# A change to a kernel

A Trainium2 kernel in raw Bass. Each change is traced through the code before it is run; then its result is given, and at the end why.

## The inputs

From the reference program:

~~~python
kernel_name = 'mk_decoder_postln_d1_seqx_r8_eb2bc0'
~~~

The reference program's inputs, by name, type and shape:

~~~text
x: float32 [2, 256, 512]
ctx_4096: float32 [2, 512, 512]
L0_attn_w_attn: float32 [512, 1536]
L0_attn_b_attn: float32 [1536]
L0_attn_w_proj: float32 [512, 512]
L0_attn_b_proj: float32 [512]
L0_xattn_Wq: float32 [512, 4096]
L0_xattn_Wk: float32 [512, 1024]
L0_xattn_Wv: float32 [512, 1024]
L0_xattn_Wo: float32 [4096, 512]
L0_xattn_q_norm_w: float32 [128]
L0_xattn_k_norm_w: float32 [128]
L0_ffn_up: float32 [16, 32, 128]
L0_ffn_down: float32 [16, 128, 32]
L0_ffn_perm: int32 [512]
~~~

## The kernel

This version passes the check below. Parts that the changes do not touch are left out, as marked.

~~~python
from contextlib import ExitStack
import concourse.bass as bass
from concourse import mybir
P = 128
ALU = mybir.AluOpType
ACT = mybir.ActivationFunctionType
AX = mybir.AxisListType
F32 = mybir.dt.float32
F32R = mybir.dt.float32r
I32 = mybir.dt.int32
B, S, D = 2, 256, 512
TOK = B * S
TT = TOK // P
KT = D // P
# ... lines 15 to 28 left out
FH, FD, FM = 16, 32, 128
HPT = P // FD
def three_passes(nc, out, a_hi, a_lo, b_hi, b_lo, first, last):
    nc.tensor.matmul(out, a_hi, b_hi, start=first, stop=False)
    nc.tensor.matmul(out, a_hi, b_lo, start=False, stop=False)
    return nc.tensor.matmul(out, a_lo, b_hi, start=False, stop=last)
def f32(ap):
    return ap.bitcast(F32)
# ... lines 37 to 39 left out
    def sb(self, name, shape, dt=F32):
        return self.ctx.enter_context(self.nc.sbuf_tensor(name, shape, dt))
    def sem(self, name):
        return self.ctx.enter_context(self.nc.semaphore(name))
# ... lines 44 to 48 left out
LN_ORDER = (0, 2, 1, 3)
def order_of_work():
    order = [("S", 0)]
    q, skipped = 0, set()
    for n in range(HB):
        if n + 1 < HB:
            order.append(("S", n + 1))
        if q not in skipped and (q % PARTS == 2 or q % (2 * PARTS) == PARTS + 4):
            skipped.add(q)
# ... lines 58 to 87 left out
def self_attention_and_keys(nc, d, k):
    with ExitStack() as ctx:
# ... lines 90 to 96 left out
        qT = t.sb("qT", [P, KT, TOK])
        kT_even = t.sb("kT_even", [P, KT, TOK])
        kT_odd = t.sb("kT_odd", [P, KT, TOK])
# ... lines 100 to 131 left out
        x, bank, ident = k.x, k.bank, k.ident
# ... lines 133 to 148 left out
        y_ps, y_sum, y_stats, y_mv = t.sem("y_ps1"), t.sem("y_sum1"), t.sem("y_stats1"), t.sem("y_mv1")
# ... lines 150 to 165 left out
        def tokens(j):
            return slice(j * P, (j + 1) * P)
# ... lines 168 to 218 left out
        def _(pool):
            nc.gpsimd.memset(ident[:], 0.0).then_inc(const, 1)
# ... lines 221 to 224 left out
            nc.gpsimd.affine_select(out=ident[:], in_=ident[:], compare_op=ALU.not_equal, fill=1.0, base=0,
# ... lines 226 to 229 left out
            def late_lo(p):
                for i in range(KT):
                    pool.wait_ge(w_his, KT * p + i + 1)
                    hi, lo = split_of(p, i)
                    nc.gpsimd.tensor_tensor(lo, w_raw[:, i, :], f32(hi), ALU.subtract).then_inc(late_los, 1)
# ... lines 235 to 243 left out
            for what, a in ORDER:
# ... lines 245 to 251 left out
                elif what == "Y":
                    done = LN_ORDER.index(a) + 1
                    pool.wait_ge(var_made, done)
# ... lines 255 to 257 left out
        def _(act):
            def weights_hi(p, i):
                act.wait_ge(w_in[i], 16 * (p + 1))
                nc.scalar.activation(split_of(p, i)[0], w_raw[:, i, :], ACT.Copy).then_inc(w_his, 1)
            def context_hi(n):
                act.wait_ge(ct_ps, n + 1)
                nc.scalar.activation(cT_hi[:, n % 2, :, :], bank[:, TRANSPOSED, :].rearrange("p (k t) -> p k t", k=KT),
                                     ACT.Copy).then_inc(ct_hi, 1)
# ... lines 266 to 272 left out
            def part(n, r):
                if r in (2, 4):
                    g = r // 2 - 1
                    w = slice(GH * g, GH * (g + 1))
                    if n >= 1:
# ... lines 278 to 280 left out
                        nc.scalar.activation(kT_st[:, (n - 1) % 2, w, :].rearrange("p h e -> p (h e)"),
                                             bank[:, TRANSPOSED, :], ACT.Copy, scale=nw[:]).then_inc(kt_out, 1)
                    if n < ROWS:
# ... lines 284 to 286 left out
                        nc.scalar.activation(k_raw[:, w, :].rearrange("p h e -> p (h e)"), bank[:, GROUP + g, :], ACT.Copy)\
# ... lines 288 to 294 left out
            for j in range(TT):
                act.wait_ge(xt_ps, j + 1)
                nc.scalar.activation(xT_hi[:, :, tokens(j)], bank[:, j, :].rearrange("p (k t) -> p k t", k=KT), ACT.Copy)\
# ... lines 298 to 301 left out
            nc.scalar.activation(cols[:], bank[:, 7, 0:2 * KT + 2], ACT.Copy).then_inc(col_out, 1)
# ... lines 303 to 315 left out
            for i in range(TT):
                act.wait_ge(v_ps, i + 1)
                nc.scalar.activation(v[:, i, :], bank[:, 4 + i, :], ACT.Copy).then_inc(v_out, 1)
            context_hi(0)
            act.wait_ge(nw_made, 1)
            for what, a in ORDER:
# ... lines 322 to 328 left out
                elif what == "AT":
                    done = LN_ORDER.index(a) + 1
                    act.wait_ge(at_ps, done)
                    nc.scalar.activation(xT_hi[:, :, tokens(a)], bank[:, a, :].rearrange("p (k t) -> p k t", k=KT), ACT.Copy)\
                        .then_inc(at_hi, 1)
                elif what == "XT":
                    done = LN_ORDER.index(a) + 1
                    act.wait_ge(x1t_ps, done)
                    nc.scalar.activation(xT_hi[:, :, tokens(a)], bank[:, a, :].rearrange("p (k t) -> p k t", k=KT), ACT.Copy)\
                        .then_inc(x1t_hi, 1)
                elif what == "WQ":
                    act.wait_ge(y_ps, TT)
                    for i in range(KT):
                        weights_hi(8, i)
                elif what == "Q":
                    act.wait_ge(q_ps, a + 1)
                    nc.scalar.activation(k.q[:, a, :], bank[:, a, :], ACT.Copy).then_inc(q_rows_out, 1)
        @block.vector
        def _(dve):
# ... lines 348 to 353 left out
            nc.vector.tensor_scalar(odd[:], even[:], -1.0, 1.0, ALU.mult, ALU.add).then_inc(mask, 1)
            def early_lo(p, i):
                dve.wait_ge(w_his, KT * p + i + 1)
                nc.vector.tensor_tensor(w_lo[:, SLOT[p], i, :], w_raw[:, i, :], f32(w_hi[:, SLOT[p], i, :]),
                                        ALU.subtract).then_inc(w_los, 1)
            def context_lo(n):
                dve.wait_ge(ct_hi, n + 1)
                nc.vector.tensor_tensor(cT_lo[:, n % 2, :, :], bank[:, TRANSPOSED, :].rearrange("p (k t) -> p k t", k=KT),
                                        f32(cT_hi[:, n % 2, :, :]), ALU.subtract).then_inc(ct_lo, 1)
            def softmax_shift(n):
# ... lines 364 to 366 left out
                for qt, (a, e, rel0) in enumerate(((0, P, P), (P, 3 * P, 0))):
                    nc.vector.tensor_tensor_reduce(out=s_sb[:, n % 2, a:e], in0=bank[:, n % 2, a:e],
                                                   in1=bias[:, h % 2, rel0:S], scale=1.0, scalar=-3e38,
                                                   op0=ALU.add, op1=ALU.max,
# ... lines 371 to 381 left out
            def take_attention(m):
                w = slice(PER_TILE * m, PER_TILE * (m + 1))
# ... lines 384 to 397 left out
            def part(n, r):
# ... lines 399 to 402 left out
                if r in (3, 5):
                    g = r // 2 - 1
                    dve.wait_ge(ksq_made, 2 * n + g + 1)
                    nc.vector.tensor_reduce(k_ss[:, GH * g:GH * (g + 1)], k_sq[:], AX.X, ALU.add).then_inc(kss_made, 1)
                if r == 5:
                    dve.wait_ge(kss_made, 2 * n + 2)
                    nc.vector.tensor_scalar(k_ms[:], k_ss[:], 1.0 / HD, RMS_EPS, ALU.mult, ALU.add).then_inc(kms_made, 1)
# ... lines 410 to 419 left out
            for j in range(TT):
                dve.wait_ge(xt_hi, j + 1)
                nc.vector.tensor_tensor(xT_lo[:, :, tokens(j)], bank[:, j, :].rearrange("p (k t) -> p k t", k=KT),
                                        f32(xT_hi[:, :, tokens(j)]), ALU.subtract).then_inc(xt_lo, 1)
# ... lines 424 to 432 left out
            for m in range(KT):
                dve.wait_ge(qk_ps, KT + m + 1)
                for dst, keep in ((kT_even, even), (kT_odd, odd)):
                    nc.vector.tensor_scalar(dst[:, m, :], bank[:, 4 + m, :], cols[:, KT + m:KT + m + 1],
                                            keep[:], ALU.add, ALU.mult).then_inc(k_out, 1)
            context_lo(0)
            for what, a in vector_order(ORDER):
# ... lines 440 to 447 left out
                elif what == "AT":
                    done = LN_ORDER.index(a) + 1
                    dve.wait_ge(at_hi, done)
                    nc.vector.tensor_tensor(xT_lo[:, :, tokens(a)], bank[:, a, :].rearrange("p (k t) -> p k t", k=KT),
                                            f32(xT_hi[:, :, tokens(a)]), ALU.subtract).then_inc(at_lo, 1)
                elif what == "Y":
                    done = LN_ORDER.index(a) + 1
                    dve.wait_ge(y_ps, done)
                    nc.vector.tensor_tensor(x[:, a, :], bank[:, a, :], x[:, a, :], ALU.add).then_inc(y_sum, 1)
                    dve.wait_ge(y_sum, done)
                    nc.vector.bn_stats(stats[:, a, :], x[:, a, :]).then_inc(y_stats, 1)
                    dve.wait_ge(y_stats, done)
                    nc.vector.bn_aggr(mv[:, a, :], stats[:, a, :]).then_inc(y_mv, 1)
                    dve.wait_ge(y_mv, done)
                    nc.vector.tensor_scalar(var[:, a:a + 1], mv[:, a, 1:2], LN_EPS, None, ALU.add).then_inc(var_made, 1)
                elif what == "LN":
                    dve.wait_ge(rstd_made, LN_ORDER.index(a) + 1)
                    nc.vector.tensor_scalar(x[:, a, :], x[:, a, :], mv[:, a, 0:1], rstd[:, a:a + 1],
                                            ALU.subtract, ALU.mult).then_inc(x1_made, 1)
                elif what == "XT":
                    done = LN_ORDER.index(a) + 1
                    dve.wait_ge(x1t_hi, done)
                    nc.vector.tensor_tensor(xT_lo[:, :, tokens(a)], bank[:, a, :].rearrange("p (k t) -> p k t", k=KT),
                                            f32(xT_hi[:, :, tokens(a)]), ALU.subtract).then_inc(x1t_lo, 1)
                elif what == "WQ":
                    for i in range(KT):
                        dve.wait_ge(w_his, KT * 8 + i + 1)
                        nc.vector.tensor_tensor(k.wq_lo[:, i, :], w_raw[:, i, :], f32(k.wq_hi[:, i, :]), ALU.subtract)\
                            .then_inc(wq_los, 1)
                elif what == "Q" and a < TT - 1:
                    dve.wait_ge(q_rows_out, a + 1)
                    for g in range(GRP):
                        w = slice(g * HD, (g + 1) * HD)
                        nc.vector.tensor_tensor_reduce(out=k.q_sq[:, a, w], in0=bank[:, a, w], in1=k.q[:, a, w],
                                                       scale=1.0, scalar=0.0, op0=ALU.mult, op1=ALU.add,
# ... lines 483 to 485 left out
        def _(pe):
            pe.wait_ge(const, 5)
            for j in range(TT):
                pe.wait_ge(x_in[j], 16)
                for i in range(KT):
                    last = nc.tensor.transpose(bank[:, j, tokens(i)], x[:, j, i * P:(i + 1) * P], ident[:])
                last.then_inc(xt_ps, 1)
            pe.wait_ge(xt_lo, TT)
            for m in range(2 * KT):
                if m == 1:
                    pe.wait_ge(bias_in, 64)
                    nc.tensor.transpose(bank[:, 7, 0:2 * KT + 2], col_rows[:], ident[0:2 * KT + 2, 0:2 * KT + 2])\
# ... lines 498 to 527 left out
            def transposes(n):
# ... lines 529 to 531 left out
                for j in range(3):
                    last = nc.tensor.transpose(bank[:, 2 + n % 2, tokens(j)], s_sb[:, n % 2, tokens(j)], ident[:])
                last.then_inc(pt_ps, 1)
            def weigh_values(n):
                h, b = pairs[n]
                w = slice(h * SA_DIM, (h + 1) * SA_DIM)
# ... lines 538 to 545 left out
            def context_transposes(n):
# ... lines 547 to 549 left out
                for i in range(KT):
                    last = nc.tensor.transpose(bank[:, TRANSPOSED, tokens(i)], c_raw[:, n % 2, tokens(i)], ident[:])
                last.then_inc(ct_ps, 1)
            def key_transposes(n, g):
# ... lines 554 to 557 left out
                for h in range(GH):
                    last = nc.tensor.transpose(bank[:, TRANSPOSED, tokens(h)], k_nrm[:, GH * g + h, :], ident[:])
# ... lines 560 to 592 left out
            for what, a in ORDER:
# ... lines 594 to 601 left out
                elif what == "AT":
                    pe.wait_ge(att_out, KT)
                    pe.wait_ge(pt_out, HB)
                    for i in range(KT):
                        last = nc.tensor.transpose(bank[:, a, tokens(i)], att[:, a, i * P:(i + 1) * P], ident[:])
                    last.then_inc(at_ps, 1)
                elif what == "Y":
# ... lines 609 to 615 left out
                    last.then_inc(y_ps, 1)
                elif what == "XT":
                    pe.wait_ge(x1_made, LN_ORDER.index(a) + 1)
                    for i in range(KT):
                        last = nc.tensor.transpose(bank[:, a, tokens(i)], x[:, a, i * P:(i + 1) * P], ident[:])
# ... lines 621 to 642 left out
class Turn:
    BEFORE = 2
    EACH = UNITS * KTL + 2 * TT + TT
    def __init__(self, i, first=False, more=True, ahead=True):
        self.i, self.first, self.more, self.ahead = i, first, more, ahead
        begin, shift = (self.BEFORE, 0) if first else (self.BEFORE - 2 + self.EACH * i, self.BEFORE - 2)
        shift = self.BEFORE if first else shift
        self.use, self.bank = {}, {}
# ... lines 651 to 659 left out
    def fillers(self, s):
        kept = []
        for f in (FILLERS if self.more else LAST_FILLERS)[s]:
            from_before = s == 0 and f is not None and f[0] == "W"
            of_next = f is not None and (f[0] == "Q" or s == 2 and f[0] == "QT")
            kept.append(None if from_before and self.first or of_next and not self.more else f)
# ... lines 666 to 688 left out
def cross_attention(nc, d, k):
    with ExitStack() as ctx:
# ... lines 691 to 702 left out
        qT_hi = t.sb("qT_hi", [P, GRP, TOK], F32R)
        qT_lo = t.sb("qT_lo", [P, GRP, TOK], F32R)
# ... lines 705 to 711 left out
        oT_hi = t.sb("oT_hi", [P, GRP, TOK], F32R)
        oT_lo = t.sb("oT_lo", [P, GRP, TOK], F32R)
        x, bank, ident = k.x, k.bank, k.ident
# ... lines 715 to 739 left out
        def turns(eng, body):
            body(Turn(0, first=True))
# ... lines 742 to 751 left out
        def column(u, j):
            g, tt = tile_of(u, j)
            return slice(tt * GRP + g, tt * GRP + g + 1)
        def columns(b):
            return slice(2 * b * GRP, 2 * (b + 1) * GRP)
# ... lines 757 to 806 left out
        def _(pool):
# ... lines 808 to 814 left out
            def split(hi, lo, raw, count, done):
                nc.gpsimd.tensor_scalar(hi, raw, 1.0, 1.0, ALU.mult, ALU.mult).then_inc(piece_hi, 1)
                pool.wait_ge(piece_hi, count + 1)
                nc.gpsimd.tensor_tensor(lo, raw, f32(hi), ALU.subtract).then_inc(done, 1)
            def keys(b, piece, i, count):
                w = slice(piece * HALF, (piece + 1) * HALF)
                wait_alone(k_in[b], 16 * i + 16)
                split(k_hi[:, b, w], k_lo[:, b, w], k_raw[b][:, w], count, k_split)
            def values(b, piece, i, count):
                w = slice(piece * HALF, (piece + 1) * HALF)
# ... lines 825 to 851 left out
            def body(turn):
# ... lines 853 to 857 left out
                if not turn.first:
# ... lines 859 to 862 left out
                if not turn.first:
# ... lines 864 to 902 left out
            for i in range(KT):
                nc.gpsimd.tensor_scalar(k.gather[:, i, :], perm_row, index_col[:, i:i + 1], None, ALU.is_equal)\
                    .then_inc(matrix_made, 1)
                nc.gpsimd.tensor_scalar(k.scatter[:, i, :], index_row, perm_cols[:, i:i + 1], None, ALU.is_equal)\
# ... lines 907 to 912 left out
        def _(act):
            def take_queries(tt, use, at):
                act.wait_ge(ring_full, use + 1)
                nc.scalar.activation(q[:, tt, :], bank[:, at, :], ACT.Copy).then_inc(q_out, 1)
            def split_queries(tt, use, at):
                act.wait_ge(ring_full, use + 1)
                nc.scalar.activation(qT_hi[:, :, tt * P:(tt + 1) * P], bank[:, at, :].rearrange("p (g t) -> p g t", g=GRP),
                                     ACT.Copy).then_inc(qt_his, 1)
# ... lines 921 to 929 left out
            for p in range(2):
                w = slice(p * HALF, (p + 1) * HALF)
                nc.scalar.activation(k_hi[:, 0, w], k_raw[0][:, w], ACT.Copy).then_inc(first_hi, 1)
            for j in range(UT):
                exponentials(j, 0, j, 2 * j)
            def body(turn):
                i = turn.i
                for s in range(UNITS):
                    for what, a in turn.scalar_order(s):
                        if what == "E":
                            exponentials(TILES * i + UT * (s + 1) + a, (s + 1) % UNITS, a, 2 * (a % 2))
                        elif what == "T":
                            act.wait_ge(ring_full, turn.use[s, what, a] + 1)
                            nc.scalar.activation(pT_hi[:, a, :], bank[:, turn.bank[s, what, a], :], ACT.Copy)\
# ... lines 944 to 948 left out
                        elif what == "O":
                            act.wait_ge(o_full, UNITS * i + s + 1)
                            g, rows = 2 * (s % 2), slice(s // 2 * S, (s // 2 + 1) * S)
                            nc.scalar.activation(oT_hi[:, g:g + 2, rows], bank[:, 7, :].rearrange("p (g t) -> p g t", g=2),
                                                 ACT.Copy).then_inc(o_his, 1)
            turns(act, body)
        @block.vector
        def _(dve):
            nc.vector.memset(flag[:], 0.0).then_inc(begun, 1)
            def sum_squares(tt, i, use, at):
                dve.wait_ge(q_out, TT * i + tt + 1 - TT)
                for g in range(GRP):
                    w = slice(g * HD, (g + 1) * HD)
                    nc.vector.tensor_tensor_reduce(out=q_sq[:, tt, w], in0=bank[:, at, w], in1=q[:, tt, w],
                                                   scale=1.0, scalar=0.0, op0=ALU.mult, op1=ALU.add,
                                                   accum_out=q_ss[:, tt * GRP + g:tt * GRP + g + 1])\
                        .then_inc(ring_out if g == GRP - 1 else ss_part, 1)
                if tt % 2:
                    dve.wait_ge(ss_part, (GRP - 1) * (TT * i + tt + 1 - TT))
                    dve.wait_ge(ring_out, use + 1)
                    nc.vector.tensor_scalar(q_ms[:, columns(tt // 2)], q_ss[:, columns(tt // 2)], 1.0 / HD, RMS_EPS,
                                            ALU.mult, ALU.add).then_inc(ms_made, 1)
# ... lines 971 to 975 left out
            def split_queries(tt, i, at):
                dve.wait_ge(qt_his, TT * i + tt + 1)
                w = slice(tt * P, (tt + 1) * P)
                nc.vector.tensor_tensor(qT_lo[:, :, w], bank[:, at, :].rearrange("p (g t) -> p g t", g=GRP),
                                        f32(qT_hi[:, :, w]), ALU.subtract).then_inc(ring_out, 1)
# ... lines 981 to 992 left out
            def add_output(tt, use, at):
                dve.wait_ge(ring_full, use + 1)
                nc.vector.tensor_tensor(x[:, tt, :], bank[:, at, :], x[:, tt, :], ALU.add).then_inc(ring_out, 1)
            for g in range(GRP):
                w = slice(g * HD, (g + 1) * HD)
                nc.vector.tensor_tensor_reduce(out=q_sq[:, TT - 1, w], in0=q[:, TT - 1, w], in1=q[:, TT - 1, w],
                                               scale=1.0, scalar=0.0, op0=ALU.mult, op1=ALU.add,
# ... lines 1000 to 1002 left out
            nc.vector.tensor_scalar(q_ms[:], q_ss[:], 1.0 / HD, RMS_EPS, ALU.mult, ALU.add).then_inc(first_ms, 1)
            for tt in range(2):
                split_queries(tt, 0, first_bank(tt))
            for p in range(2):
                w = slice(p * HALF, (p + 1) * HALF)
                dve.wait_ge(first_hi, p + 1)
                nc.vector.tensor_tensor(k_lo[:, 0, w], k_raw[0][:, w], f32(k_hi[:, 0, w]), ALU.subtract)\
                    .then_inc(k_split, 1)
            def statistics(i):
# ... lines 1012 to 1015 left out
                nc.vector.tensor_scalar(k.var[:, i:i + 1], k.mv[:, 0, i, 1:2], LN_EPS, None, ALU.add).then_inc(var_made, 1)
            def normalise(i):
                dve.wait_ge(rstd_made, i + 1)
                nc.vector.tensor_scalar(x[:, i, :], x[:, i, :], k.mv[:, 0, i, 0:1], k.rstd[:, i:i + 1],
                                        ALU.subtract, ALU.mult).then_inc(x2_made, 1)
# ... lines 1021 to 1028 left out
            def body(turn):
                i = turn.i
                for s in range(UNITS):
                    u, n = (s + 1) % UNITS, TILES * i + UT * (s + 1)
                    for what, a in turn.vector_order(s):
# ... lines 1034 to 1037 left out
                        elif what == "T":
                            dve.wait_ge(pt_his, KTL * (UNITS * i + s) + a + 1)
                            nc.vector.tensor_tensor(pT_lo[:, a, :], bank[:, turn.bank[s, what, a], :],
                                                    f32(pT_hi[:, a, :]), ALU.subtract).then_inc(ring_out, 1)
# ... lines 1042 to 1047 left out
                        elif what == "O":
                            dve.wait_ge(o_his, UNITS * i + s + 1)
                            g, rows = 2 * (s % 2), slice(s // 2 * S, (s // 2 + 1) * S)
                            nc.vector.tensor_tensor(oT_lo[:, g:g + 2, rows],
                                                    bank[:, 7, :].rearrange("p (g t) -> p g t", g=2),
                                                    f32(oT_hi[:, g:g + 2, rows]), ALU.subtract).then_inc(o_out, 1)
                    if s == 0 and not turn.first:
# ... lines 1055 to 1069 left out
        def _(pe):
            def ring_free(use):
                pe.wait_ge(ring_out, use - RING + 1)
            def queries(tt, use, at):
                ring_free(use)
                for m in range(KT):
                    w = slice(tt * P, (tt + 1) * P)
# ... lines 1077 to 1079 left out
            def transposed_queries(tt, i, use, at, first=False):
                if not first:
                    pe.wait_ge(q_out, TT * i + tt + 1 - TT)
                if not (first and use < RING):
                    ring_free(use)
                for g in range(GRP):
                    last = nc.tensor.transpose(bank[:, at, g * P:(g + 1) * P], q[:, tt, g * HD:(g + 1) * HD], ident[:])
                last.then_inc(ring_full, 1)
            def scores(n, u, j, at, early=False):
                g, tt = tile_of(u, j)
                b, w = u // 2, slice(tt * P, (tt + 1) * P)
                if not early:
                    pe.wait_ge(exp_made, n - 1)
                for a_hi, k_part, start, stop in ((qT_hi, k_hi, True, False), (qT_hi, k_lo, False, False),
                                                  (qT_lo, k_hi, False, True)):
                    for c in range(2):
                        last = nc.tensor.matmul(bank[:, at + c, 0:HALF], a_hi[:, g, w],
                                                k_part[:, b, c * HALF:(c + 1) * HALF], start=start, stop=stop)
                last.then_inc(s_full, 1)
            def output(tt, i, use, at):
                pe.wait_ge(o_out, UNITS * i + 2 * (tt // 2) + 2)
                w = slice(tt * P, (tt + 1) * P)
                ring_free(use)
                for g in range(GRP):
                    last = three_passes(nc, bank[:, at, :], oT_hi[:, g, w], oT_lo[:, g, w],
                                        wo_hi[:, g, :], wo_lo[:, g, :], g == 0, g == GRP - 1)
                last.then_inc(ring_full, 1)
            for tt in range(2):
                transposed_queries(tt, 0, tt, first_bank(tt), first=True)
            pe.wait_ge(ring_out, Turn.BEFORE)
            pe.wait_ge(k_split, 2)
            for j in range(UT):
                scores(j, 0, j, 2 * j, early=True)
            def body(turn):
                i = turn.i
                for s in range(UNITS):
                    u, b = (s + 1) % UNITS, s // 2
                    for what, a in turn.tensor_order(s):
                        use, at = turn.use.get((s, what, a)), turn.bank.get((s, what, a))
                        if what == "S":
                            if a == 0 and s == 1:
                                pe.wait_ge(k_split, PIECE * i + 4)
                                pe.wait_ge(ring_out, turn.use[0, "QT", 3] + 1)
                            if a == 0 and s == 3:
                                pe.wait_ge(k_split, PIECE * i + 6)
                                pe.wait_ge(ring_out, turn.use[2, "QT", 1] + 1)
                            scores(TILES * i + UT * (s + 1) + a, u, a, 2 * (a % 2))
                        elif what == "T":
                            if not (turn.first and use < RING):
                                ring_free(use)
                            for j in range(UT):
                                if a == 0 and turn.first and s == 0 and j == 0:
                                    pe.wait_ge(prob_made, UT)
                                elif a == 0:
                                    pe.wait_ge(prob_made, TILES * i + UT * s + j + 1)
                                last = nc.tensor.transpose(bank[:, at, j * P:(j + 1) * P],
                                                           prob[:, UT * (s % 2) + j, a * P:(a + 1) * P], ident[:])
                            last.then_inc(ring_full, 1)
                        elif what == "O":
                            if a == 0:
                                if not (turn.first and s == 0):
                                    pe.wait_ge(o_out, UNITS * i + s)
                                pe.wait_ge(v_split, PIECE * i + 2 * b + 2)
                            pe.wait_ge(ring_out, turn.use[s, "T", a] + 1)
                            w = slice(a * HD, (a + 1) * HD)
                            last = three_passes(nc, bank[:, 7, :], v_hi[:, b, w], v_lo[:, b, w],
                                                pT_hi[:, a, :], pT_lo[:, a, :], a == 0, a == KTL - 1)
                            if a == KTL - 1:
                                last.then_inc(o_full, 1)
                        elif what == "Q":
                            if a == 0:
                                pe.wait_ge(wq_split, PIECE * i + PIECE)
                            queries(a, use, at)
                        elif what == "QT":
                            transposed_queries(a, i if s == 0 else i + 1, use, at, turn.first and s == 0)
                        elif what == "W" and s < 2:
                            output(a, i - 1, use, at)
                        elif what == "W":
                            if a == 0:
                                pe.wait_ge(wo_split, PIECE * i + PIECE)
                            output(a, i, use, at)
                if not turn.more:
                    for r in range(2):
                        output(2 + r, i, turn.end + r, last_banks[r])
            turns(pe, body)
def feed_forward(nc, d, k):
    with ExitStack() as ctx:
        t = Tensors(nc, ctx)
        up = t.sb("up_w", [P, FH // HPT, FM])
        up_hi = t.sb("up_hi", [P, FH // HPT, FM], F32R)
        up_lo = t.sb("up_lo", [P, FH // HPT, FM], F32R)
        down = t.sb("down_w", [P, FH // HPT, HPT, FD])
        xT_hi = t.sb("x2T_hi", [P, KT, TOK], F32R)
# ... lines 1173 to 1179 stand in the diff
        up_in, down_in, out_stored = t.sem("up_in"), t.sem("down_in"), t.sem("out_stored")
        up_his, up_los = t.sem("up_his"), t.sem("up_los")
        y_sum, y_stats, y_mv = t.sem("y_sum2"), t.sem("y_stats2"), t.sem("y_mv2")
        var_made, rstd_made, ln_made = t.sem("var_made2"), t.sem("rstd_made2"), t.sem("ln_made2")
        x2_made = t.sem("x2_rest_made")
        xt_ps, xt_hi, xt_lo = t.sem("x2t_ps"), t.sem("x2t_hi"), t.sem("x2t_lo")
# ... lines 1186 to 1191 stand in the diff
        @block.sync
        def _(sp):
            sp.dma_start(up[:], d["up"].rearrange("(t q) e m -> (q e) t m", q=HPT)).then_inc(up_in, 16)
            sp.dma_start(down[:].rearrange("p t q e -> p (t q) e"), d["down"].rearrange("h m e -> m h e"))\
                .then_inc(down_in, 16)
            for i in range(TT):
                sp.wait_ge(ln_made, i + 1)
                sp.dma_start(d["out"].rearrange("b s d -> (b s) d")[tokens(i), :], x[:, i, :])\
                    .then_inc(out_stored, 16)
            sp.wait_ge(out_stored, 16 * TT)
        @block.gpsimd
        def _(pool):
            pool.wait_ge(up_in, 16)
            nc.gpsimd.tensor_scalar(up_hi[:], up[:], 1.0, 1.0, ALU.mult, ALU.mult).then_inc(up_his, 1)
            pool.wait_ge(up_his, 1)
            nc.gpsimd.tensor_tensor(up_lo[:], up[:], f32(up_hi[:]), ALU.subtract).then_inc(up_los, 1)
            for i in range(TT):
                pool.wait_ge(var_made, i + 1)
                nc.gpsimd.tensor_tensor(k.rstd[:, TT + i:TT + i + 1], k.var[:, TT + i:TT + i + 1], k.minus_half[:, 0:1], ALU.pow)\
# ... lines 1211 to 1216 stand in the diff
                    .then_inc(xt_hi, 1)
# ... lines 1218 to 1239 stand in the diff
                nc.vector.bn_stats(k.stats[:, i, :], x[:, i, :]).then_inc(y_stats, 1)
                dve.wait_ge(y_stats, i + 1)
                nc.vector.bn_aggr(k.mv[:, 1, i, :], k.stats[:, i, :]).then_inc(y_mv, 1)
                dve.wait_ge(y_mv, i + 1)
                nc.vector.tensor_scalar(k.var[:, TT + i:TT + i + 1], k.mv[:, 1, i, 1:2], LN_EPS, None, ALU.add)\
                    .then_inc(var_made, 1)
            def normalise(i):
                dve.wait_ge(rstd_made, i + 1)
                nc.vector.tensor_scalar(x[:, i, :], x[:, i, :], k.mv[:, 1, i, 0:1], k.rstd[:, TT + i:TT + i + 1],
                                        ALU.subtract, ALU.mult).then_inc(ln_made, 1)
            for i in (2, 3):
                nc.vector.tensor_scalar(x[:, i, :], x[:, i, :], k.mv[:, 0, i, 0:1], k.rstd[:, i:i + 1],
                                        ALU.subtract, ALU.mult).then_inc(x2_made, 1)
            for j in range(TT):
                dve.wait_ge(xt_hi, j + 1)
                nc.vector.tensor_tensor(xT_lo[:, :, tokens(j)], bank[:, j, :].rearrange("p (k t) -> p k t", k=KT),
                                        f32(xT_hi[:, :, tokens(j)]), ALU.subtract).then_inc(xt_lo, 1)
# ... lines 1257 to 1272 stand in the diff
                    normalise(i - 1)
            normalise(TT - 1)
        @block.tensor
        def _(pe):
            for j in range(TT):
                if j >= 2:
                    pe.wait_ge(x2_made, j - 1)
                for i in range(KT):
                    last = nc.tensor.transpose(bank[:, j, tokens(i)], x[:, j, i * P:(i + 1) * P], ident[:])
                last.then_inc(xt_ps, 1)
            def permute(i, b):
                w = slice(b * S, (b + 1) * S)
                for j in range(KT):
                    nc.tensor.matmul(bank[:, 4 + i, w], gather[:, j, tokens(i)], xT_hi[:, j, w], start=j == 0, stop=False)
                    last = nc.tensor.matmul(bank[:, 4 + i, w], gather[:, j, tokens(i)], xT_lo[:, j, w], start=False,
                                            stop=j == KT - 1)
# ... lines 1289 to 1332 stand in the diff
    with ExitStack() as ctx:
        t = Tensors(nc, ctx)
        k = Kept()
        k.x = t.sb("x_rows", [P, TT, D])
        k.x1_hi = t.sb("x1_hi", [P, KT, TOK], F32R)
        k.x1_lo = t.sb("x1_lo", [P, KT, TOK], F32R)
        k.wq_raw = t.sb("wq_raw", [P, KT, D])
        k.wq_hi = t.sb("wq_hi", [P, KT, D], F32R)
        k.wq_lo = t.sb("wq_lo", [P, KT, D], F32R)
        k.q = t.sb("q_rows", [P, TT, D])
        k.q_sq = t.sb("q_sq", [P, TT, D])
        k.k_raw0 = t.sb("xk_raw0", [P, KEYS])
        k.k_in = [t.sem("xk_in0"), t.sem("xk_in1")]
        k.q_ss = t.sb("q_ss", [P, TT * GRP])
        k.q_ms = t.sb("q_ms", [P, TT * GRP])
        k.q_inv = t.sb("q_inv", [P, TT * GRP])
        k.q_rms = t.sb("q_rms", [P, TT * GRP])
        k.minus_half = t.sb("minus_half", [P, TT * GRP])
        k.stats = t.sb("stats", [P, TT, 6])
        k.mv = t.sb("mv", [P, 2, TT, 2])
        k.var = t.sb("var", [P, 2 * TT])
        k.rstd = t.sb("rstd", [P, 2 * TT])
        k.gather = k.wq_hi
        k.scatter = k.wq_lo
        k.ident = t.sb("ident", [P, P])
        k.bank = ctx.enter_context(nc.psum_tensor("bank", [P, 8, 512], F32))
        k.kT_dram = nc.dram_tensor("kT_by_head", [KVH, HD, B * KEYS], F32, kind="Internal").ap()
        k.v_dram = nc.dram_tensor("v_by_head", [KVH, P, B * KEYS], F32, kind="Internal").ap()
        self_attention_and_keys(nc, d, k)
        cross_attention(nc, d, k)
        feed_forward(nc, d, k)
_INS = {"x": "x", "ctx": "ctx_4096", "w_attn": "L0_attn_w_attn", "b_attn": "L0_attn_b_attn",
        "w_proj": "L0_attn_w_proj", "b_proj": "L0_attn_b_proj", "Wq": "L0_xattn_Wq", "Wk": "L0_xattn_Wk",
        "Wv": "L0_xattn_Wv", "Wo": "L0_xattn_Wo", "q_norm": "L0_xattn_q_norm_w", "k_norm": "L0_xattn_k_norm_w",
        "up": "L0_ffn_up", "down": "L0_ffn_down", "perm": "L0_ffn_perm"}
def kernel(**inputs):
    import numpy as np
    import concourse.bacc as bacc
    from concourse.bass_utils import run_bass_kernel_spmd
    nc = bacc.Bacc("TRN2", target_bir_lowering=False, num_devices=1)
    arrays, d = {}, {}
    for name, given in _INS.items():
        a = np.ascontiguousarray(inputs[given])
        arrays[f"in_{name}"] = a
        d[name] = nc.dram_tensor(f"in_{name}", a.shape, mybir.dt.from_np(a.dtype), kind="ExternalInput").ap()
    d["out"] = nc.dram_tensor("out", (B, S, D), F32, kind="ExternalOutput").ap()
    build(nc, d)
    return run_bass_kernel_spmd(nc, [arrays], core_ids=[0]).results[0]["out"]
~~~

## The check

Each version is built for the chip and then run in the instruction-level simulator with its race detector on. The run must end, and the outputs must be finite and agree with the reference within bounds. A version can fail by a data race, a semaphore race, a deadlock, NaN or inf, wrong values, a read of memory that it has not written, or a refusal by the build. The simulator fills memory that was never written with NaN and refuses most reads of bytes that still belong to an earlier tile.

## Change 1, to the kernel above

~~~diff
--- before.py
+++ after.py
@@ -1173,7 +1173,8 @@
         xT_lo = t.sb("x2T_lo", [P, KT, TOK], F32R)
         tT_hi = t.sb("tT_hi", [P, KT, TOK], F32R)
         tT_lo = t.sb("tT_lo", [P, KT, TOK], F32R)
-        hid = t.sb("hid", [P, 2, HPT, TOK])
+        hid = t.sb("hid", [P, KT, HPT, TOK])
+        warm = t.sb("gelu_warm", [P, 1])
         yT_hi = t.sb("yT_hi", [P, KT, TOK], F32R)
         yT_lo = t.sb("yT_lo", [P, KT, TOK], F32R)
         x, bank, ident, gather, scatter = k.x, k.bank, k.ident, k.gather, k.scatter
@@ -1186,6 +1187,9 @@
         t_ps, t_hi, t_lo = t.sem("t_ps"), t.sem("t_hi"), t.sem("t_lo")
         h_ps, h_out = t.sem("h_ps"), t.sem("h_out")
         y_ps, y_hi, y_lo, z_ps = t.sem("y_ps2"), t.sem("y_hi2"), t.sem("y_lo2"), t.sem("z_ps")
+        warm_done, last_y_hi = t.sem("gelu_warm_done"), t.sem("last_y_hi")
+        Y_BANK = (4, 0, 1, 4)
+        Z_BANK = (2, 3, 5, 6)
         block = ctx.enter_context(nc.Block())
         def tokens(j):
             return slice(j * P, (j + 1) * P)
@@ -1211,6 +1215,7 @@
                     .then_inc(rstd_made, 1)
         @block.scalar
         def _(act):
+            nc.scalar.activation(warm[:], ident[:, 0:1], ACT.Gelu).then_inc(warm_done, 1)
             for j in range(TT):
                 act.wait_ge(xt_ps, j + 1)
                 nc.scalar.activation(xT_hi[:, :, tokens(j)], bank[:, j, :].rearrange("p (k t) -> p k t", k=KT), ACT.Copy)\
@@ -1218,22 +1223,16 @@
             def permuted_hi(i):
                 act.wait_ge(t_ps, i + 1)
                 nc.scalar.activation(tT_hi[:, i, :], bank[:, 4 + i, :], ACT.Copy).then_inc(t_hi, 1)
-            def result_hi(i):
-                act.wait_ge(y_ps, i + 1)
-                nc.scalar.activation(yT_hi[:, i, :], bank[:, 4 + i, :], ACT.Copy).then_inc(y_hi, 1)
             def gelus(i):
                 for r in range(HPT):
-                    if r == 0 and i >= 2:
-                        act.wait_ge(y_ps, i - 1)
                     act.wait_ge(h_ps, HPT * i + r + 1)
-                    nc.scalar.activation(hid[:, i % 2, r, :], bank[:, r, :], ACT.Gelu).then_inc(h_out, 1)
+                    nc.scalar.activation(hid[:, i, r, :], bank[:, 4 * (i % 2) + r, :], ACT.Gelu).then_inc(h_out, 1)
             for i in range(KT):
                 permuted_hi(i)
             for i in range(KT):
                 gelus(i)
-                if i > 0:
-                    result_hi(i - 1)
-            result_hi(KT - 1)
+            act.wait_ge(y_ps, KT)
+            nc.scalar.activation(yT_hi[:, KT - 1, :], bank[:, Y_BANK[KT - 1], :], ACT.Copy).then_inc(last_y_hi, 1)
         @block.vector
         def _(dve):
             def statistics(i):
@@ -1257,16 +1256,22 @@
             def permuted_lo(i):
                 dve.wait_ge(t_hi, i + 1)
                 nc.vector.tensor_tensor(tT_lo[:, i, :], bank[:, 4 + i, :], f32(tT_hi[:, i, :]), ALU.subtract).then_inc(t_lo, 1)
-            def result_lo(i):
-                dve.wait_ge(y_hi, i + 1)
-                nc.vector.tensor_tensor(yT_lo[:, i, :], bank[:, 4 + i, :], f32(yT_hi[:, i, :]), ALU.subtract).then_inc(y_lo, 1)
+            def result_split(i):
+                if i < KT - 1:
+                    dve.wait_ge(y_ps, i + 1)
+                    nc.vector.tensor_copy(yT_hi[:, i, :], bank[:, Y_BANK[i], :]).then_inc(y_hi, 1)
+                    dve.wait_ge(y_hi, i + 1)
+                else:
+                    dve.wait_ge(last_y_hi, 1)
+                nc.vector.tensor_tensor(yT_lo[:, i, :], bank[:, Y_BANK[i], :], f32(yT_hi[:, i, :]), ALU.subtract)\
+                    .then_inc(y_lo, 1)
             for i in range(KT):
                 permuted_lo(i)
             for i in range(KT):
-                result_lo(i)
+                result_split(i)
             for i in range(TT):
                 dve.wait_ge(z_ps, i + 1)
-                nc.vector.tensor_tensor(x[:, i, :], bank[:, i, :], x[:, i, :], ALU.add).then_inc(y_sum, 1)
+                nc.vector.tensor_tensor(x[:, i, :], bank[:, Z_BANK[i], :], x[:, i, :], ALU.add).then_inc(y_sum, 1)
                 dve.wait_ge(y_sum, i + 1)
                 statistics(i)
                 if i > 0:
@@ -1289,44 +1294,58 @@
                 if b == B - 1:
                     last.then_inc(t_ps, 1)
             def up_products(i):
-                pe.wait_ge(t_lo, i + 1)
                 if i == 0:
+                    pe.wait_ge(t_lo, 1)
                     pe.wait_ge(up_los, 1)
+                elif i == 1:
+                    pe.wait_ge(t_lo, KT)
                 else:
-                    pe.wait_ge(h_out, HPT * i)
+                    pe.wait_ge(h_out, HPT * (i - 1))
+                if i == 3:
+                    pe.wait_ge(y_lo, 1)
                 for weights, rows, first, last in ((up_hi, tT_hi, True, False), (up_lo, tT_hi, False, False),
                                                    (up_hi, tT_lo, False, True)):
                     for r in range(HPT):
                         q = slice(FD * r, FD * (r + 1))
-                        done = nc.tensor.matmul(bank[:, r, :], weights[q, i, :], rows[q, i, :], start=first, stop=last)
+                        done = nc.tensor.matmul(bank[:, 4 * (i % 2) + r, :], weights[q, i, :], rows[q, i, :], start=first,
+                                                stop=last)
                         if last:
                             done.then_inc(h_ps, 1)
             def down_products(i):
                 if i == 0:
                     pe.wait_ge(down_in, 16)
-                pe.wait_ge(h_out, HPT * (i + 1))
+                pe.wait_ge(h_out, min(HPT * KT, HPT * (i + 1) + (1 if i < 2 else 0)))
                 for r in range(HPT):
-                    last = nc.tensor.matmul(bank[FD * r:FD * (r + 1), 4 + i, :], down[:, i, r, :], hid[:, i % 2, r, :],
+                    last = nc.tensor.matmul(bank[FD * r:FD * (r + 1), Y_BANK[i], :], down[:, i, r, :], hid[:, i, r, :],
                                             start=True, stop=True)
                 last.then_inc(y_ps, 1)
+            def scatter_group(i, js):
+                pe.wait_ge(y_lo, i + 1)
+                for j in js:
+                    w = slice(j * P, (j + 1) * P)
+                    nc.tensor.matmul(bank[:, Z_BANK[j], :], yT_hi[:, i, w], scatter[:, i, :], start=i == 0, stop=False)
+                    last = nc.tensor.matmul(bank[:, Z_BANK[j], :], yT_lo[:, i, w], scatter[:, i, :], start=False,
+                                            stop=i == KT - 1)
+                    if i == KT - 1:
+                        last.then_inc(z_ps, 1)
             for b in range(B):
                 pe.wait_ge(xt_lo, S // P * (b + 1))
                 for i in range(KT):
                     permute(i, b)
-            for i in range(KT):
-                up_products(i)
-                if i > 0:
-                    down_products(i - 1)
-            down_products(KT - 1)
-            for j in range(TT):
-                w = slice(j * P, (j + 1) * P)
-                for i in range(KT):
-                    if j == 0:
-                        pe.wait_ge(y_lo, i + 1)
-                    nc.tensor.matmul(bank[:, j, :], yT_hi[:, i, w], scatter[:, i, :], start=i == 0, stop=False)
-                    last = nc.tensor.matmul(bank[:, j, :], yT_lo[:, i, w], scatter[:, i, :], start=False,
-                                            stop=i == KT - 1)
-                last.then_inc(z_ps, 1)
+            up_products(0)
+            up_products(1)
+            up_products(2)
+            down_products(0)
+            up_products(3)
+            down_products(1)
+            down_products(2)
+            scatter_group(0, (0, 1))
+            scatter_group(1, (0, 1))
+            down_products(3)
+            scatter_group(0, (2, 3))
+            scatter_group(1, (2, 3))
+            scatter_group(2, range(TT))
+            scatter_group(3, range(TT))
 class Kept:
     pass
 def build(nc, d):
~~~

### Trace

1. The diff, hunk by hunk.
- `hid` grows from 2 to KT=4 slots. `warm` [P,1] is new.
- Semaphores `warm_done` and `last_y_hi` are new, with the tables `Y_BANK = (4, 0, 1, 4)` and `Z_BANK = (2, 3, 5, 6)`.
- ACT gains a Gelu on `ident[:, 0:1]` into `warm`.
- ACT `gelus` reads bank `4*(i%2)+r`, writes `hid[:, i, r, :]` and loses its `y_ps` wait. `result_hi` is gone except for index 3.
- DVE `result_split` makes hi and lo for i<3, and only lo for i=3. The final add reads `Z_BANK[i]`.
- PE has new waits in `up_products` and `down_products`, the new `scatter_group`, and a new order of calls.

2. Shapes and space. HPT = 128//32 = 4 and KT = 4. `hid` goes from 16 KiB to 32 KiB per partition. The printed feed-forward tensors are up x3 at 6 KiB, down 2 KiB, xT/tT/yT pairs 48 KiB and `hid` 32 KiB, so 88 KiB. The Kept tensors of 8 KiB number eight (x, x1 pair, wq three, q, q_sq), so 64 KiB, plus one key buffer and small ones. That is far under the roughly 208 KiB which the Trainium skill's SBUF page gives as usable, so space closes.

3. The warm instruction. It reads `ident`, written by Pool in the first phase and used by PE in all phases; two reads do not conflict. `warm` is written once and never read. Could it hit bytes still used by the previous phase? PE's first transposes, j = 0 and 1, likewise start with no semaphore wait, on x rows from the previous block, and `up` is loaded unwaited; all rest on the same block boundary. `warm_done` has one increment, no waiter, and no line reuses it. Its neighbour, the Copy into `xT_hi`, touches other bytes.

4. up(0) writes banks 0-3. Those last held the x transposes. `pe.wait_ge(xt_lo, S // P * (b + 1))` reaches 4 at b=1, and each xt_lo follows the ACT read through xt_hi, so both readers are done. `t_lo>=1` and `up_los>=1` cover the operands. ACT and DVE may still be reading banks 5-7 for the permuted split, which are different banks.

5. up(1) writes banks 4-7. Is a permuted bank still being read? `pe.wait_ge(t_lo, KT)` requires all four DVE subtractions, each behind its `t_hi`. Free. The same wait supplies tT_hi/tT_lo for i=2 and 3, which no longer wait for t_lo themselves.

6. up(2) writes banks 0-3 after `h_out >= 4*(2-1) = 4`, which is gelu(0) complete. Writing ahead keeps h_ps meaning intact: gelu(i), r waits 4i+r+1, and the increments come from PE in program order, 1-4, 5-8, 9-12, 13-16. The tensor page of the Trainium skill states that matmuls complete in program order, even across row tiles. Each row tile r has its own bank within a pass, so no two row tiles write one bank together.

7. down(0) writes bank 4. The wait is `min(16, 4+1) = 5`. h_out 5 is gelu(1), r=0, the reader of bank 4, and it also implies hid slot 0 complete. ACT then reads banks 5, 6, 7. No bank is shared. The four outputs start at partitions 0, 32, 64, 96, so each `start=True` clears only its own quadrant.

8. up(3) writes banks 4-7 after `h_out >= 8` and `y_lo >= 1`. gelu(1) is done with all four banks. y_lo 1 is the DVE subtraction from bank 4, issued after `y_hi >= 1`, so the copy out of bank 4 is done as well. Can this wait be circular? DVE needs y_ps 1 from down(0), issued before up(3); down(0) needs gelu(1), r=0, from up(1). No cycle.

9. down(1) writes bank 0. The wait is `min(16, 8+1) = 9`, gelu(2) r=0, which reads bank 0. down(2) writes bank 1 with `min(16, 12) = 12`, all of gelu(2), including r=1 on bank 1. ACT's later gelu(3) reads only banks 4-7. hid slots are distinct, so dropping the old reuse wait leaves no write after read.

10. scatter_group(0,(0,1)) writes banks 2 and 3. They were last read by gelu(2), r=2 and 3, covered by h_out 12. `y_lo >= 1` gives yT slot 0; the group for i=1 waits y_lo 2. DVE meanwhile reads bank 0 or 1, never 2 or 3.

11. down(3) writes bank 4 after h_out 16. Is bank 4's earlier result still needed? y_lo 1 was met before up(3). The later groups use banks 5 and 6, whose last readers are gelu(3), r=1 and 2, complete by 16. Bank 4 is then read by ACT after `y_ps >= 4`, and by DVE only after `last_y_hi >= 1`, so they do not collide. PE goes on in 2, 3, 5, 6.

12. Accumulation across interleaving. For j=0, `start` is true only at i=0 hi; later passes into bank 2 are i=0 lo, then i=1, 2, 3. Nothing else starts a group in banks 2 or 3 after scatter_group(0,(0,1)), nor in 5 or 6 after scatter_group(0,(2,3)). Each of the four output tiles gets all eight products once. z_ps rises 1..4 in j order in group 3, and DVE reads `Z_BANK[i]` after `z_ps >= i+1`; bank 2 is finished while PE is in 3, 5 or 6.

13. The split chain. For i=0..2 DVE writes yT_hi, increments y_hi and waits i+1 before reading it. For i=3 ACT writes yT_hi[3]; DVE waits last_y_hi, subtracts and raises y_lo to 4. PE waits y_lo 4, so it sees both halves. y_hi stops at 3 and nothing waits for 4.

14. Is `tensor_copy` from fp32 PSUM to an F32R SBUF tile legal and rounding? VectorE may read any dtype from PSUM, and it has one tensor input. The Trainium skill does not say how fp32r is rounded. The output dtype is F32R as with ACT's Copy and DVE's F32R subtractions. lo is computed from the hi actually stored, so hi+lo matches the source. This is the least proven operand, without a line that refutes it.

15. Deadlock overall. ACT: permuted, gelus 0-3, last hi. DVE: permuted, splits 0-3, adds. PE's group 0 needs y_lo 1, group 1 needs y_lo 2 from down(1), both earlier. down(3) needs gelu(3) from up(3), earlier. group 3 needs down(3), ACT and DVE, and neither of these waits on a later PE instruction.

16. Weighing. No count or bank disagrees. The riskiest new access is down(0) into bank 4 while gelu(1) runs, with up(3) overwriting it later. It is closed by `HPT * (i + 1) + (1 if i < 2 else 0)` and `pe.wait_ge(y_lo, 1)`. What remains is mild doubt on the F32R copy. The forecast is that the version passes.

Verdict before the run: it passes the check (chance of passing: 91 in 100).

### Result

The version passed the check. It also gave the right result on a Trainium2 chip.

## Why change 1 passed

A near version failed with a semaphore race:

~~~text
SemaphoreRace: Activation (I-8192) increments semaphore 237:y_hi2 from 3 to 4 and is not ordered after DVE (I-8224)'s wait for it >= 3, which can be met by DVE (I-8222) (incremented it to 3) and also by this update: on hardware the wait may pass after either.
~~~

From that version to this one:

~~~diff
--- before.py
+++ after.py
@@ -1188,5 +1188,5 @@
         h_ps, h_out = t.sem("h_ps"), t.sem("h_out")
         y_ps, y_hi, y_lo, z_ps = t.sem("y_ps2"), t.sem("y_hi2"), t.sem("y_lo2"), t.sem("z_ps")
-        warm_done = t.sem("gelu_warm_done")
+        warm_done, last_y_hi = t.sem("gelu_warm_done"), t.sem("last_y_hi")
         Y_BANK = (4, 0, 1, 4)
         Z_BANK = (2, 3, 5, 6)
@@ -1233,5 +1233,5 @@
                 gelus(i)
             act.wait_ge(y_ps, KT)
-            nc.scalar.activation(yT_hi[:, KT - 1, :], bank[:, Y_BANK[KT - 1], :], ACT.Copy).then_inc(y_hi, 1)
+            nc.scalar.activation(yT_hi[:, KT - 1, :], bank[:, Y_BANK[KT - 1], :], ACT.Copy).then_inc(last_y_hi, 1)
         @block.vector
         def _(dve):
@@ -1261,5 +1261,7 @@
                     dve.wait_ge(y_ps, i + 1)
                     nc.vector.tensor_copy(yT_hi[:, i, :], bank[:, Y_BANK[i], :]).then_inc(y_hi, 1)
-                dve.wait_ge(y_hi, i + 1)
+                    dve.wait_ge(y_hi, i + 1)
+                else:
+                    dve.wait_ge(last_y_hi, 1)
                 nc.vector.tensor_tensor(yT_lo[:, i, :], bank[:, Y_BANK[i], :], f32(yT_hi[:, i, :]), ALU.subtract)\
                     .then_inc(y_lo, 1)
~~~

It could most easily break at the semaphore for `yT_hi`, because DVE now makes slices 0 to 2 and ACT makes slice 3. ACT issues slice 3 after `act.wait_ge(y_ps, KT)`. The fourth `y_ps` comes from `down_products(3)`, and before it PE has waited only for `h_out` 16 and, in `scatter_group(1, (0, 1))`, for `y_lo` 2. No wait there needs `y_hi` 3 or `y_lo` 3, so DVE may not yet have finished the third hi, or may still be at its wait for it, when ACT finishes the fourth.

In the near version both engines raised `y_hi`. The message names this case: ACT's step from 3 to 4 is not ordered after DVE's wait for `>= 3`, which either increment could meet. In this version ACT raises `last_y_hi`, DVE waits `dve.wait_ge(last_y_hi, 1)` for slice 3, and `y_hi` has DVE alone as its incrementer. The message reports a breach of the rule that a wait must not be reachable by a second increment ordered neither after the wait nor after the increments it counts.

The banks hold too: `h_out` 5, 9, 12 and 16 free banks 4, 0, 1 and 4 before the four down products, and `pe.wait_ge(y_lo, 1)` keeps `up_products(3)` off bank 4 until the first result has been split.

The trace in hindsight. Step 13 comes nearest to the deciding point: it gives `y_hi` to DVE for i=0..2 and `last_y_hi` to ACT for i=3, and counts `y_hi` to 3. It checks data readiness only; it does not ask whether the fourth hi is ordered after DVE's third hi or after its wait for it, so the reason for two semaphores is missing. Step 16 names the bank 4 reuse as the riskiest access instead; steps 7 and 8 close it soundly. Step 3 rests partly on the block boundary, argued from unwaited neighbours. Step 14 left the fp32 PSUM to F32R `tensor_copy` as a doubt; the build, the simulator and the right result on the chip settle it for this use.

To carry over. When a change moves some of a semaphore's increments to another engine, check for each wait whether the other engine's increment is ordered after that wait or after the increments that it counts; trace what the later increment really waits for, here `h_out` 16 and `y_lo` 2 but neither `y_hi` 3 nor `y_lo` 3.
